# A change to a kernel

A Trainium2 kernel in raw Bass. Each change is traced through the code before it is run; then its result is given, and at the end why.

## The inputs

From the reference program:

~~~python
kernel_name = 'mk_vit_tower_d1_tok_img768_r4_f9647e'
~~~

The reference program's inputs, by name, type and shape:

~~~text
x: float32 [16, 3, 96, 96]
L0_tok_conv_w: float32 [192, 3, 16, 16]
L0_tok_conv_b: float32 [192]
L0_tok_pos_table: float32 [1024, 192]
L0_attn_norm1_w: float32 [192]
L0_attn_in_proj_W: float32 [192, 1025]
L0_attn_conv_w: float32 [640, 4]
L0_attn_conv_b: float32 [640]
L0_attn_dt_bias: float32 [1]
L0_attn_A_log: float32 [1]
L0_attn_D: float32 [1]
L0_attn_ssm_norm_w: float32 [384]
L0_attn_out_proj_W: float32 [384, 192]
L0_attn_norm2_w: float32 [192]
L0_attn_mlp_W1: float32 [192, 768]
L0_attn_mlp_W2: float32 [768, 192]
L0_ffn_Wg: float32 [192, 8]
L0_ffn_W1: float32 [8, 192, 384]
L0_ffn_b1: float32 [8, 384]
L0_ffn_W2: float32 [8, 384, 192]
L0_ffn_b2: float32 [8, 192]
~~~

## The kernel

This version passes the check below. Parts that the changes do not touch are left out, as marked.

~~~python
from contextlib import ExitStack
import concourse.bass as bass
from concourse import mybir
ALU = mybir.AluOpType
ACT = mybir.ActivationFunctionType
F32 = mybir.dt.float32
F32R = mybir.dt.float32r
U32 = mybir.dt.uint32
P = 128
IMAGES, LENGTH = 16, 36
T = IMAGES * LENGTH
D = 192
REST = D - P
PATCH_CHUNKS = 768 // P
INNER = 384
IC = INNER // P
STATE = 128
TAPS = 4
PROJ = 2 * INNER + 2 * STATE + 1
FF = 768
FC = FF // P
EXPERTS = 8
HID = 384
HC = HID // P
EPS = 1e-5
TILES = [(k * P, min(P, T - k * P)) for k in range((T + P - 1) // P)]
NT = len(TILES)
HALF_TILES = [range(0, 2), range(2, NT)]
HALVES = [(0, 2 * P), (2 * P, T - 2 * P)]
PER = 3
GROUP = PER * LENGTH
GROUPS = [(g * GROUP, min(GROUP, T - g * GROUP)) for g in range((T + GROUP - 1) // GROUP)]
NG = len(GROUPS)
FULL = T // GROUP
LAST = T - FULL * GROUP
B_, C_, X0 = 0, 1, 2
CONV_SRC = [3, 4, 0, 1, 2]
PROJ_COL = [INNER + P * s for s in CONV_SRC] + [P * j for j in range(IC)]
NQ = len(CONV_SRC)
ITEMS = [(0, 0), (1, 0), (2, 0), (3, 0), (0, 1), (1, 1), (2, 1), (3, 1)] + \
    [(q, h) for q in range(4, NQ + IC) for h in range(2)]
V_CONVW = 0
V_CONVB = V_CONVW + NQ * TAPS
V_N1A = V_CONVB + NQ
# ... lines 45 to 53 left out
V_ALL = V_WGC + EXPERTS
EXPERT_W1 = 2 * HID
EXPERT_W2 = HC * D
SPREAD = 32 + EXPERTS
def build(nc, patches, posbias, vectors, in_proj, out_proj, mlp1, mlp2, first, second, b2, out):
    with ExitStack() as ctx:
        def sb(name, shape, dt=F32):
            return ctx.enter_context(nc.sbuf_tensor(name, shape, dt))
        def sem(name):
            return ctx.enter_context(nc.semaphore(name))
        bank = [ctx.enter_context(nc.psum_tensor(f"bank{i}", [P, 512], F32)) for i in range(8)]
        TILE_BANK = bank[0:5]
        WORK = bank[5:8]
        TURN = [(bank[0][:, 0:256], bank[1][0:REST, 0:256]), (bank[2][:, 0:320], bank[3][0:REST, 0:320])]
# ... lines 68 to 73 stand in the diff
        def scan_pair(n, m, first_bank, second_bank):
            return first_bank[0:m, n * GROUP:n * GROUP + m] if n < 4 else \
                second_bank[0:m, (n - 4) * GROUP:(n - 4) * GROUP + m]
        pt = sb("pt", [P, PATCH_CHUNKS, T + D])
        pos = sb("pos", [P, NT + 1, D])
        vec = sb("vec", [P, V_ALL])
        w_in = sb("w_in", [P, 2, PROJ])
        w_out = sb("w_out", [P, IC, D])
        w_m1 = sb("w_m1", [P, 2, FF])
        w_m2 = sb("w_m2", [P, FC, D])
        w_e1 = [sb(f"w_e1{s}", [P, EXPERT_W1 + HC]) for s in range(2)]
        w_e2 = [sb(f"w_e2{s}", [P, HC, D]) for s in range(2)]
        b2_sb = sb("b2_sb", [SPREAD, D])
# ... lines 87 to 90 left out
        m1_h = sb("m1_h", [P, 2, FF], F32R)
# ... lines 92 to 95 left out
        e2 = [sb(f"e2{s}", [P, HC, 2, D], F32R) for s in range(2)]
        wg_h = sb("wg_h", [P, 2, EXPERTS], F32R)
        wg_l = sb("wg_l", [P, 2, EXPERTS], F32R)
        b2s = sb("b2s", [SPREAD, 2, D], F32R)
        ident = sb("ident", [P, P])
        upto = sb("upto", [GROUP, GROUP])
        after = sb("after", [GROUP, GROUP])
        skip = sb("skip", [GROUP, GROUP])
        ones = sb("ones", [P, 1])
# ... lines 105 to 115 left out
        ss3 = sb("ss3", [P, NT])
# ... lines 117 to 121 left out
        xraw = sb("xraw", [P, NQ, T])
        hid = sb("hid", [P, FC, T])
        conv = hid[:, 0:NQ, :]
# ... lines 125 to 128 left out
        yz2 = w_in[:, :, :].rearrange("p a n -> p (a n)")[:, 0:IC * T].rearrange("p (c t) -> p c t", c=IC)
# ... lines 130 to 134 left out
        dtv = sb("dtv", [GROUP, NG])
        dt_abs = sb("dt_abs", [GROUP, NG])
        dt_exp = sb("dt_exp", [GROUP, NG])
        dt_ln = sb("dt_ln", [GROUP, NG])
        dt_pos = sb("dt_pos", [GROUP, NG])
        dt = sb("dt", [GROUP, NG])
        exp_a = sb("exp_a", [GROUP, 1])
        da = sb("da", [GROUP, NG])
        da_after, decay, mix = (
            t[0:GROUP, :, :].rearrange("p k n -> p (k n)")[:, 0:NG * GROUP].rearrange("p (g n) -> p g n", g=NG)
            for t in (rows, res, acc))
        xt = xraw[0:GROUP, :, :].rearrange("p q t -> p (q t)")[:, 0:NG * INNER].rearrange(
            "p (g c) -> p g c", g=NG)
        scoreT = rows[0:EXPERTS, :, :].rearrange("e k n -> e (k n)")[:, 0:T]
        cwT = res[0:EXPERTS, :, :].rearrange("e k n -> e (k n)")[:, 0:T]
        gate_rows = nc.dram_tensor("gate_rows", (EXPERTS, T), F32).ap()
        cs = sb("cs", [SPREAD, T], F32R)
# ... lines 152 to 161 left out
        ld_patch = [sem(f"ld_patch{c}") for c in range(PATCH_CHUNKS)]
# ... lines 163 to 168 left out
        pool_own, act_own, dve_own = sem("pool_own"), sem("act_own"), sem("dve_own")
# ... lines 170 to 172 left out
        m1_hi, m1_lo = sem("m1_hi"), sem("m1_lo")
        m2_hi, m2_lo = sem("m2_hi"), sem("m2_lo")
        wg_ready, b2_hi, b2_ready = sem("wg_ready"), sem("b2_hi"), sem("b2_ready")
# ... lines 176 to 178 left out
        base_ready, power_done = sem("base_ready"), sem("power_done")
        xln_done, rows_done = sem("xln_done"), sem("rows_done")
        turned, turned_hi, turned_lo = sem("turned"), sem("turned_hi"), sem("turned_lo")
        proj_done, proj_used = sem("proj_done"), sem("proj_used")
        dtr_done, dtr_read, dtc_done, dt_in, dt_soft = (sem("dtr_done"), sem("dtr_read"), sem("dtc_done"),
# ... lines 184 to 196 stand in the diff
        mlp_done, h1_half, h1_done = sem("mlp_done"), sem("h1_half"), sem("h1_done")
        gate_done, gate_read, score_done = sem("gate_done"), sem("gate_read"), sem("score_done")
        gs_done, gap_done, th_done, cw_done = (sem("gs_done"), sem("gap_done"), sem("th_done"),
                                               sem("cw_done"))
        weight1_done = sem("weight1_done")
        y0_done, y0_half, y0_used = sem("y0_done"), sem("y0_half"), sem("y0_used")
        cwT_done, cwT_hi, cwT_copy, cwT_lo = (sem("cwT_done"), sem("cwT_hi"), sem("cwT_copy"),
                                              sem("cwT_lo"))
# ... lines 205 to 216 stand in the diff
            return -(-(TILES[k][0] + TILES[k][1]) // GROUP)
        block = ctx.enter_context(nc.Block())
        @block.sync
        def _(sp):
            for c in range(PATCH_CHUNKS):
                sp.dma_start(pt[:, c, :], patches[c]).then_inc(ld_patch[c], 16)
                if c == 1:
# ... lines 224 to 230 stand in the diff
            sp.dma_start(b2_sb[32:SPREAD, :], b2).then_inc(ld_b2, 16)
            sp.dma_start(w_m1[:, :, :], mlp1).then_inc(ld_m1, 16)
            sp.dma_start(w_m2[:, :, :], mlp2).then_inc(ld_m2, 16)
            for e in range(2):
                sp.dma_start(w_e1[e][:, :], first[e]).then_inc(ld_e1[e], 16)
                sp.dma_start(w_e2[e][:, :, :], second[e]).then_inc(ld_e2[e], 16)
            sp.wait_ge(up_used, MLP_UPS + UPS + HC)
            sp.dma_start(w_e1[0][:, :], first[2]).then_inc(ld_e1[0], 16)
            sp.wait_ge(cwT_copy, 2)
            sp.dma_start(gate_rows[:, :], cwT).then_inc(st_gate, 16)
# ... lines 241 to 247 left out
            sp.wait_ge(up_used, MLP_UPS + 2 * UPS)
# ... lines 249 to 254 left out
            with sp.Fori(0, PERIODS // 2 - 1) as i:
                for s in range(2):
                    sp.wait_ge(up_used, i * (2 * UPS) + (MLP_UPS + (s + 3) * UPS))
# ... lines 258 to 263 left out
            for k, (t0, m) in enumerate(TILES):
# ... lines 265 to 268 left out
        def _(pool):
            own = [0]
            def link(ins):
                own[0] += 1
                ins.then_inc(pool_own, 1)
                pool.wait_ge(pool_own, own[0])
            g = nc.gpsimd
            def power(t, a, b):
                g.tensor_tensor(t[:, a:b], t[:, a:b], minus_half[:, 0:b - a], ALU.pow).then_inc(power_done, 1)
            link(g.memset(ident[:, :], 0.0))
            g.affine_select(out=ident[:, :], in_=ident[:, :], compare_op=ALU.not_equal, fill=1.0, base=0,
                            pattern=[[-1, P]], channel_multiplier=1).then_inc(consts, 1)
            g.memset(ones[:, :], 1.0).then_inc(consts, 1)
            g.memset(minus_half[:, :], -0.5).then_inc(consts, 1)
            for m, low, high in ((upto, (0, 0), (0, 1)), (after, (-1, -1), (LENGTH - 1, 0))):
                v = m[:, :].rearrange("r (j c) -> r j c", j=PER)
                link(g.memset(m[:, :], 1.0))
                link(g.affine_select(out=v, in_=v, compare_op=ALU.is_ge, fill=0.0, base=low[0],
                                     pattern=[[-LENGTH, PER], [low[1], LENGTH]], channel_multiplier=1))
                g.affine_select(out=v, in_=v, compare_op=ALU.is_ge, fill=0.0, base=high[0],
                                pattern=[[LENGTH, PER], [high[1], LENGTH]],
# ... lines 290 to 292 left out
            g.memset(cs[:, :].bitcast(F32), 0.0).then_inc(zeroed, 1)
            g.memset(b2s[:, :, :].bitcast(F32), 0.0).then_inc(b2_zeroed, 1)
            pool.wait_ge(ld_vec, 16)
            pool.wait_ge(consts, 6)
            g.tensor_scalar(skip[:, :], ident[0:GROUP, 0:GROUP], vec[0:GROUP, V_D:V_D + 1], 0.0, ALU.mult,
                            ALU.add).then_inc(skip_ready, 1)
            for n, tiles in enumerate(HALF_TILES):
                pool.wait_ge(base_ready, n + 1)
                power(ustd, tiles.start, tiles.stop)
            power(rstd, 0, NT)
            pool.wait_ge(power_done, POW_3)
# ... lines 304 to 319 stand in the diff
            for n in range(NG):
                g.tensor_scalar(da_after[:, n, :], after[:, :], da[:, n:n + 1], 0.0, ALU.mult, ALU.add)\
                    .then_inc(da_ready, 1)
            pool.wait_ge(exp_done, 3)
            g.tensor_tensor(decay[:, 0:FULL, :], decay[:, 0:FULL, :],
                            upto[:, :].rearrange("r (a c) -> r a c", a=1).broadcast_to([GROUP, FULL, GROUP]),
                            ALU.mult).then_inc(decay_done, 1)
            g.tensor_tensor(decay[0:LAST, FULL, 0:LAST], decay[0:LAST, FULL, 0:LAST], upto[0:LAST, 0:LAST],
                            ALU.mult).then_inc(decay_done, 1)
            for n, (t0, m) in enumerate(GROUPS):
# ... lines 330 to 346 stand in the diff
                link(g.tensor_scalar(s, s, 1.0 / D, EPS, ALU.mult, ALU.add))
                power(ss4, tiles.start, tiles.stop)
            pool.wait_ge(m2_hi, 1)
            g.tensor_tensor(m2[:, :, 1, :], w_m2[:, :, :], m2[:, :, 0, :].bitcast(F32), ALU.subtract)\
                .then_inc(m2_lo, 1)
# ... lines 352 to 362 left out
            low2(0, 3)
            for n, tiles in enumerate(HALF_TILES):
                pool.wait_ge(base_ready, 3 + n)
                power(rstd, tiles.start, tiles.stop)
            low1(0, w1_at(2))
# ... lines 368 to 374 stand in the diff
            pool.wait_ge(cwT_lo, 1)
            low1(1, w1_at(3))
            low2(0, w2_at(2))
            with pool.Fori(0, PERIODS // 2 - 1) as i:
                for s in range(2):
# ... lines 380 to 383 left out
        def _(act):
            a = nc.scalar
            own = [0]
            def link(ins):
                own[0] += 1
                ins.then_inc(act_own, 1)
                act.wait_ge(act_own, own[0])
            a.preload_act_table_set("natural_log_exp_and_others")
            act.wait_ge(ld_vec, 16)
            a.activation(exp_a[:, :], vec[0:GROUP, V_ALOG:V_ALOG + 1], ACT.Exp).then_inc(a_ready, 1)
            act.wait_ge(ld_in, 16)
            for j, v in enumerate((V_N1A, V_N1C)):
                a.activation(in_h[:, j, :], w_in[:, j, :], ACT.Copy, scale=vec[:, v:v + 1]).then_inc(in_hi, 1)
            act.wait_ge(ld_out, 16)
            for c in range(IC):
                a.activation(out_h[:, c, :], w_out[:, c, :], ACT.Copy,
                             scale=vec[:, V_SSM + c:V_SSM + c + 1]).then_inc(out_hi, 1)
# ... lines 401 to 406 left out
            def take_item(n):
# ... lines 408 to 411 left out
                if q >= NQ:
                    a.activation(zs[:, q - NQ, t0:t0 + m], src, ACT.Silu).then_inc(proj_used, 1)
                    return
                w = V_CONVW + CONV_SRC[q] * TAPS + TAPS - 1
                b = V_CONVB + CONV_SRC[q]
                a.copy(xraw[:, q, t0:t0 + m], src)
                a.activation(conv[:, q, t0:t0 + m], src, ACT.Identity, scale=vec[:, w:w + 1],
                             bias=vec[:, b:b + 1]).then_inc(proj_used, 1)
# ... lines 420 to 426 left out
            for (t0, m), src in zip(HALVES, DT_ROW):
# ... lines 428 to 440 left out
            a.activation(decay[:, 4, :], bank[0][0:GROUP, 0:GROUP], ACT.Exp).then_inc(exp_done, 1)
# ... lines 442 to 444 left out
            def silu(q):
                act.wait_ge(conv_done, q + 1)
                a.activation(conv[:, q, :], conv[:, q, :], ACT.Silu).then_inc(silu_done, 1)
# ... lines 448 to 455 left out
            for n in range(0, NG, 2):
                m = GROUPS[n][1]
                act.wait_ge(xt_done, n + 1)
                a.copy(xt[0:m, n, :], XT[0][0:m, 0:INNER]).then_inc(xt_even, 1)
            a.preload_act_table_set("gelu_and_others")
            for n, (t0, m) in enumerate(GROUPS):
                act.wait_ge(yz_done, n + 1)
                a.activation(yz2[:, :, t0:t0 + m], yz[:, :, t0:t0 + m], ACT.Square).then_inc(yz_sq, 1)
# ... lines 464 to 466 left out
            for k, (t0, m) in enumerate(TILES):
# ... lines 468 to 474 left out
            def gelu(bk, chunk, h, ups, bias):
                t0, m = HALVES[h]
                act.wait_ge(up_done, ups)
                a.activation(hid[:, chunk, t0:t0 + m], bk[:, 0:m], ACT.Gelu, bias=bias)\
                    .then_inc(up_used, 1)
# ... lines 480 to 486 left out
            for n in range(MLP_UPS):
# ... lines 488 to 496 left out
            def expert_gelu(s, j, ups):
                h, c = divmod(j, HC)
                gelu(work(j), s * HC + c, h, ups, w_e1[s][:, EXPERT_W1 + c:EXPERT_W1 + c + 1])
            def expert_high(s, j, before):
                h, c = divmod(j, HC)
                t0, m = HALVES[h]
                if isinstance(before, int) and before == 0:
                    act.wait_ge(up_used, MLP_UPS + j + 1 if h == 0 else MLP_UPS + UPS + j - HC + 1)
                else:
                    act.wait_ge(scaled, before + (j + 1 - UPS))
                a.copy(hid_h[:, s * HC + c, t0:t0 + m], hid[:, s * HC + c, t0:t0 + m]).then_inc(hid_hi, 1)
            turn_high(4)
            for j in range(2 * HC):
                expert_gelu(j // HC, j % HC, MLP_UPS + j + 1)
                if j == 0:
                    turn_high(5)
            expert_high(0, 0, 0)
            act.wait_ge(gate_done, 1)
            for (t0, m), bk in zip(HALVES, (bank[1], bank[4])):
                a.copy(scoreT[:, t0:t0 + m], bk[0:EXPERTS, 0:m]).then_inc(gate_read, 1)
# ... lines 517 to 526 stand in the diff
            act.wait_ge(cwT_done, 1)
            for t0, t1, bk in GATE_T:
                a.copy(cwT[:, t0:t1], bk[0:EXPERTS, 0:t1 - t0]).then_inc(cwT_copy, 1)
            expert_high(1, 0, UPS)
            high1(0, 32)
            expert_high(1, 1, UPS)
            expert_high(1, 2, UPS)
# ... lines 534 to 552 stand in the diff
        def _(dve):
            v = nc.vector
            own = [0]
            def step(ins):
                own[0] += 1
                ins.then_inc(dve_own, 1)
            def link(ins):
                step(ins)
                dve.wait_ge(dve_own, own[0])
            for small in (mv, rstd, ustd, ss3, ss4, dtv, gs):
                step(v.memset(small[:], 1.0))
            dve.wait_ge(ld_vec, 16)
            wg = vec[:, V_WGA:V_ALL].rearrange("p (a e) -> p a e", a=2)
            link(v.tensor_copy(wg_h[:, :, :], wg))
            v.tensor_tensor(wg_l[:, :, :], wg, wg_h[:, :, :].bitcast(F32), ALU.subtract).then_inc(wg_ready, 1)
            for j, (w, r) in enumerate(((V_N1A, P), (V_N1C, REST))):
                dve.wait_ge(in_hi, j + 1)
                v.scalar_tensor_tensor(in_l[0:r, j, :], w_in[0:r, j, :], vec[0:r, w:w + 1],
                                       in_h[0:r, j, :].bitcast(F32), ALU.mult, ALU.subtract).then_inc(in_lo, 1)
            dve.wait_ge(ld_pos, 16)
            link(v.tensor_tensor(pos[:, 0:NT, :], pos[:, 0:NT, :],
                                 pos[:, NT:NT + 1, :].broadcast_to([P, NT, D]), ALU.add))
            def embed(k):
                m = TILES[k][1]
                dve.wait_ge(tok_done, k + 1)
                v.tensor_tensor(h0[0:m, k, :], TILE_BANK[k][0:m, 0:D], pos[0:m, k, :], ALU.add)\
                    .then_inc(h0_done, 1)
            def embed_stats(k, last):
                m = TILES[k][1]
                dve.wait_ge(h0_done, k + 1)
                link(v.bn_stats(stats[0:m, k, :], h0[0:m, k, :]))
                ins = v.bn_aggr(mv[0:m, k, :], stats[0:m, k, :])
                (link if last else step)(ins)
            def embed_base(tiles):
                a, b = tiles.start, tiles.stop
                v.tensor_scalar(ustd[:, a:b], mv[:, a:b, 1], 1.0 + EPS, EPS * EPS, ALU.mult, ALU.add)\
                    .then_inc(base_ready, 1)
            def embed_rows(n):
                dve.wait_ge(power_done, POW_U + n + 1)
                for k in HALF_TILES[n]:
                    m = TILES[k][1]
                    v.tensor_scalar(rows[0:m, k, :], h0[0:m, k, :], mv[0:m, k, 0:1], ustd[0:m, k:k + 1],
                                    ALU.subtract, ALU.mult).then_inc(rows_done, 1)
# ... lines 596 to 608 left out
            embed_base(HALF_TILES[0])
# ... lines 610 to 614 left out
            for k in (3, 4):
                m = TILES[k][1]
                dve.wait_ge(h0_done, k + 1)
                step(v.bn_stats(stats[0:m, k, :], h0[0:m, k, :]))
            turn_low(0)
            dve.wait_ge(dve_own, own[0])
            for k in (3, 4):
                m = TILES[k][1]
                step(v.bn_aggr(mv[0:m, k, :], stats[0:m, k, :]))
            dve.wait_ge(dve_own, own[0])
            link(v.tensor_scalar(rstd[:, :], mv[:, :, 1], EPS, None, ALU.add))
            embed_base(HALF_TILES[1])
            embed_rows(1)
            dve.wait_ge(power_done, POW_X + 1)
            for k, (t0, m) in enumerate(TILES[0:2]):
                v.tensor_scalar(xln[0:m, k, :], h0[0:m, k, :], mv[0:m, k, 0:1], rstd[0:m, k:k + 1],
                                ALU.subtract, ALU.mult).then_inc(xln_done, 1)
            turn_low(1)
            for k in range(2, NT):
                m = TILES[k][1]
                v.tensor_scalar(xln[0:m, k, :], h0[0:m, k, :], mv[0:m, k, 0:1], rstd[0:m, k:k + 1],
                                ALU.subtract, ALU.mult).then_inc(xln_done, 1)
            for c in range(IC):
# ... lines 638 to 675 stand in the diff
                v.scalar_tensor_tensor(mix[0:m, n, 0:m], scan_pair(n, m, bank[4], bank[2]), dt[0:m, n:n + 1],
                                       decay[0:m, n, 0:m], ALU.mult, ALU.mult).then_inc(mix_raw, 1)
            for n in range(1, NG, 2):
                m = GROUPS[n][1]
                dve.wait_ge(xt_done, n + 1)
                v.tensor_copy(xt[0:m, n, :], XT[1][0:m, 0:INNER]).then_inc(xt_odd, 1)
            for n in range(NG + 2):
                if n < NG:
                    t0, m = GROUPS[n]
                    dve.wait_ge(y_done, n + 1)
                    src = work(n)[:, 0:IC * m].rearrange("p (c t) -> p c t", c=IC)
                    v.tensor_tensor(yz[:, :, t0:t0 + m], src, zs[:, :, t0:t0 + m], ALU.mult)\
                        .then_inc(yz_done, 1)
                if 1 <= n <= NG:
                    t0, m = GROUPS[n - 1]
# ... lines 691 to 705 stand in the diff
            def mlp_rows(n):
                dve.wait_ge(power_done, POW_4 + n + 1)
                for k in HALF_TILES[n]:
                    m = TILES[k][1]
                    v.tensor_scalar(rows[0:m, k, :], res[0:m, k, :], ss4[0:m, k:k + 1], None, ALU.mult)\
# ... lines 711 to 720 left out
            def split_hidden(n):
                h, c = divmod(n, FC)
                t0, m = HALVES[h]
                dve.wait_ge(up_used, n + 1)
                link(v.tensor_copy(hid_h[:, c, t0:t0 + m], hid[:, c, t0:t0 + m]))
                v.tensor_tensor(hid_l[:, c, t0:t0 + m], hid[:, c, t0:t0 + m],
                                hid_h[:, c, t0:t0 + m].bitcast(F32), ALU.subtract).then_inc(hid_split, 1)
            for n in range(MLP_UPS):
# ... lines 729 to 731 left out
            def second_residual(k):
                m = TILES[k][1]
                dve.wait_ge(mlp_done, k + 1)
                v.tensor_tensor(acc[0:m, k, :], TILE_BANK[k][0:m, 0:D], h0[0:m, k, :], ALU.add)\
                    .then_inc(h1_half, 1)
                dve.wait_ge(h1_half, k + 1)
                v.tensor_tensor(acc[0:m, k, :], TILE_BANK[k][0:m, D:2 * D], acc[0:m, k, :], ALU.add)\
                    .then_inc(h1_done, 1)
                dve.wait_ge(h1_done, k + 1)
                link(v.bn_stats(stats[0:m, k, :], acc[0:m, k, :]))
                link(v.bn_aggr(mv[0:m, k, :], stats[0:m, k, :]))
            def second_base(tiles):
                a, b = tiles.start, tiles.stop
                v.tensor_scalar(rstd[:, a:b], mv[:, a:b, 1], EPS, None, ALU.add).then_inc(base_ready, 1)
            def expert_rows(n):
                dve.wait_ge(power_done, POW_2 + n + 1)
                for k in HALF_TILES[n]:
                    m = TILES[k][1]
                    v.tensor_scalar(rows[0:m, k, :], acc[0:m, k, :], mv[0:m, k, 0:1], rstd[0:m, k:k + 1],
                                    ALU.subtract, ALU.mult).then_inc(rows_done, 1)
            second_residual(0)
            second_residual(1)
            second_base(HALF_TILES[0])
# ... lines 755 to 759 left out
            second_base(HALF_TILES[1])
            expert_rows(1)
            turn_low(5)
            def weigh(e, s, j, before):
# ... lines 764 to 771 left out
                dve.wait_ge(up_used, before + (MLP_UPS + j + 1))
                v.tensor_tensor(hid[:, s * HC + c, t0:t0 + m], hid[:, s * HC + c, t0:t0 + m], weight,
                                ALU.mult).then_inc(scaled, 1)
            def expert_low(s, j, before):
                h, c = divmod(j, HC)
                t0, m = HALVES[h]
                dve.wait_ge(hid_hi, before + (j + 1))
                v.tensor_tensor(hid_l[:, s * HC + c, t0:t0 + m], hid[:, s * HC + c, t0:t0 + m],
                                hid_h[:, s * HC + c, t0:t0 + m].bitcast(F32), ALU.subtract)\
                    .then_inc(hid_split, 1)
# ... lines 782 to 790 left out
            for k in range(NT):
                step(v.max(top[:, k, :], gs[:, k, :]))
            dve.wait_ge(dve_own, own[0])
            v.tensor_tensor(gap[:, :], top[:, :, 0], top[:, :, 1], ALU.subtract).then_inc(gap_done, 1)
            for k in range(NT):
                step(v.max_index(top_i[:, k, :], top[:, k, :], gs[:, k, :]))
            dve.wait_ge(dve_own, own[0])
            step(v.tensor_copy(top_f[:, :, :], top_i[:, :, 0:2]))
            dve.wait_ge(th_done, 1)
            step(v.tensor_scalar(prob[:, :, 0], th[:, :], 0.5, 0.5, ALU.mult, ALU.add))
            step(v.tensor_scalar(prob[:, :, 1], th[:, :], -0.5, 0.5, ALU.mult, ALU.add))
            dve.wait_ge(dve_own, own[0] - 2)
            dve.wait_ge(consts, 6)
            link(v.tensor_tensor(chosen[:, :, :, :].rearrange("p k j e -> p (k j) e"),
# ... lines 805 to 808 left out
            expert_low(0, 2, 0)
            link(v.tensor_tensor(share[:, :, :, :].rearrange("p k j e -> p (k j) e"),
                                 chosen[:, :, :, :].rearrange("p k j e -> p (k j) e"),
                                 prob[:, :, :].rearrange("p k (j a) -> p (k j) a", a=1).broadcast_to(
                                     [P, 2 * NT, EXPERTS]), ALU.mult))
            v.tensor_tensor(cw[:, :, :], share[:, :, 0, :], share[:, :, 1, :], ALU.add).then_inc(cw_done, 1)
            for j in range(HC, UPS):
                expert_low(0, j, 0)
# ... lines 817 to 819 left out
            def combine(k):
                m = TILES[k][1]
                dve.wait_ge(y0_done, k + 1)
                dve.wait_ge(cw_done, 1)
                v.scalar_tensor_tensor(acc[0:m, k, :], TILE_BANK[k][0:m, 0:D], cw[0:m, k, 0:1],
                                       acc[0:m, k, :], ALU.mult, ALU.add).then_inc(y0_half, 1)
            def combine_rest(k):
                m = TILES[k][1]
                dve.wait_ge(y0_half, k + 1)
                v.scalar_tensor_tensor(acc[0:m, k, :], TILE_BANK[k][0:m, D:2 * D], cw[0:m, k, 0:1],
                                       acc[0:m, k, :], ALU.mult, ALU.add).then_inc(y0_used, 1)
            combine(0)
            expert_low(1, 0, UPS)
            combine_rest(0)
            combine(1)
            expert_low(1, 1, UPS)
            combine_rest(1)
            expert_low(1, 2, UPS)
            combine(2)
            expert_low(1, 3, UPS)
            combine_rest(2)
            combine(3)
            expert_low(1, 4, UPS)
            combine_rest(3)
            combine(4)
# ... lines 845 to 855 stand in the diff
            expert(3, 1, 3 * UPS)
            dve.wait_ge(ld_cb, 16 * (EXPERTS - 4))
            with dve.Fori(0, PERIODS // 2 - 1) as i:
                for s in range(2):
                    expert(i * 2 + (s + 4), s, i * (2 * UPS) + (s + 4) * UPS)
            for k, (t0, m) in enumerate(TILES):
                dve.wait_ge(moe_done, k + 1)
                v.tensor_tensor(acc[0:m, k, :], TILE_BANK[k][0:m, 0:D], acc[0:m, k, :], ALU.add)\
                    .then_inc(sum_half, 1)
                dve.wait_ge(sum_half, k + 1)
                v.tensor_tensor(acc[0:m, k, :], TILE_BANK[k][0:m, D:2 * D], acc[0:m, k, :], ALU.add)\
                    .then_inc(sum_done, 1)
        @block.tensor
        def _(pe):
            mm = nc.tensor.matmul
            turn_to = nc.tensor.transpose
            for c in range(PATCH_CHUNKS):
                pe.wait_ge(ld_patch[c], 16)
                for k, (t0, m) in enumerate(TILES):
                    ins = mm(TILE_BANK[k][0:m, 0:D], pt[:, c, t0:t0 + m], pt[:, c, T:T + D],
                             start=(c == 0), stop=(c == PATCH_CHUNKS - 1))
                    if c == PATCH_CHUNKS - 1:
                        ins.then_inc(tok_done, 1)
            def turn(n):
                at0, width = HALVES[n % 2]
                toA, toB = TURN[n % 2]
                for k in HALF_TILES[n % 2]:
                    t0, m = TILES[k]
                    at = t0 - at0
                    pe.wait_ge(rows_done, NT * (n // 2) + k + 1)
                    turn_to(toA[:, at:at + m], rows[0:m, k, 0:P], ident[0:m, 0:m])
                    ins = turn_to(toB[:, at:at + m], rows[0:m, k, P:D], ident[0:m, 0:m])
                ins.then_inc(turned, 1)
            def product192(dst, w_h, w_l, c0, n, t0, m):
                wah, wch = w_h[:, 0, c0:c0 + n], w_h[:, 1, c0:c0 + n]
                wal, wcl = w_l[:, 0, c0:c0 + n], w_l[0:REST, 1, c0:c0 + n]
                mm(dst, wah, xa_h[:, t0:t0 + m], start=True, stop=False)
                mm(dst, wah, xa_l[:, t0:t0 + m], start=False, stop=False)
                mm(dst, wal, xa_h[:, t0:t0 + m], start=False, stop=False)
                mm(dst, wch, xc[:, t0:t0 + m], start=False, stop=False)
                return mm(dst, wcl, xc[0:REST, t0:t0 + m], start=False, stop=True)
            def item(n):
                q, h = ITEMS[n]
                t0, m = HALVES[h]
                if n >= 4:
                    pe.wait_ge(proj_used, n - 3)
# ... lines 902 to 906 left out
            item(0)
            item(1)
            turn(1)
            item(2)
            item(3)
            pe.wait_ge(turned_lo, 4)
            item(4)
            item(5)
            for (t0, m), dst in zip(HALVES, DT_ROW):
                ins = product192(dst, in_h, in_l, PROJ - 1, 1, t0, m)
            ins.then_inc(dtr_done, 1)
            item(6)
            item(7)
            pe.wait_ge(dtr_read, 2)
            for n, (t0, m) in enumerate(GROUPS):
                ins = mm(DT_COL[0:m, n:n + 1], dt_row[:, t0:t0 + m], ones[0:1, :], start=True, stop=True)
            ins.then_inc(dtc_done, 1)
            item(8)
            item(9)
            item(10)
            item(11)
            for n, (t0, m) in enumerate(GROUPS):
                pe.wait_ge(da_ready, n + 1)
                ins = mm(scan_pair(n, m, bank[3], bank[0]), da_after[0:m, n, 0:m], upto[0:m, 0:m],
                         start=True, stop=True)
                if n in (3, NG - 1):
                    ins.then_inc(seg_done, 1)
            item(12)
            item(13)
            pe.wait_ge(silu_done, 2)
            for n, (t0, m) in enumerate(GROUPS):
                ins = mm(scan_pair(n, m, bank[4], bank[2]), conv[:, B_, t0:t0 + m], conv[:, C_, t0:t0 + m],
                         start=True, stop=True)
                if n in (3, NG - 1):
                    ins.then_inc(g_done, 1)
            item(14)
            item(15)
            pe.wait_ge(silu_done, NQ)
            pe.wait_ge(exp_done, 3)
            for n, (t0, m) in enumerate(GROUPS):
                if n >= 2:
                    pe.wait_ge(xt_odd if n % 2 else xt_even, n // 2)
                for c in range(IC):
                    ins = turn_to(XT[n % 2][0:m, c * P:(c + 1) * P], conv[:, X0 + c, t0:t0 + m], ident[:, :])
                ins.then_inc(xt_done, 1)
            def mixed(n):
                t0, m = GROUPS[n]
                pe.wait_ge(xt_odd if n % 2 else xt_even, n // 2 + 1)
                pe.wait_ge(mix_done, n + 1)
                if n >= 3:
                    pe.wait_ge(yz_done, n - 2)
                for c in range(IC):
# ... lines 959 to 972 stand in the diff
                    mm(dst, yz_h[:, c, t0:t0 + m], out_h[:, c, :], start=(c == 0), stop=False)
                    mm(dst, yz_h[:, c, t0:t0 + m], out_l[:, c, :], start=False, stop=False)
                    ins = mm(dst, yz_l[:, c, t0:t0 + m], out_h[:, c, :], start=False, stop=(c == IC - 1))
                ins.then_inc(out_done, 1)
            pe.wait_ge(proj_used, len(ITEMS))
            for n in range(4):
                mixed(n)
            pe.wait_ge(xt_even, NG // 2)
# ... lines 981 to 997 stand in the diff
                t0, m = TILES[k]
                both, high = TILE_BANK[k][0:m, 0:2 * D], TILE_BANK[k][0:m, 0:D]
                for c in range(chunks):
                    pair = w[:, c, :, :].rearrange("p a n -> p (a n)")
                    mm(both, hid_h[:, chunk0 + c, t0:t0 + m], pair, start=start and c == 0, stop=False)
                    ins = mm(high, hid_l[:, chunk0 + c, t0:t0 + m], w[:, c, 0, :], start=False,
# ... lines 1004 to 1007 left out
            for n in range(MLP_UPS):
# ... lines 1009 to 1014 left out
                if n >= 3:
                    pe.wait_ge(up_used, n - 2)
                product192(work(n)[:, 0:m], m1_h, m1_l, c * P, P, t0, m).then_inc(up_done, 1)
            pe.wait_ge(m2_lo, 1)
            for k in range(NT):
                if k == NT - 1:
                    turn(4)
                pe.wait_ge(hid_split, FC if k in HALF_TILES[0] else 2 * FC)
# ... lines 1023 to 1026 left out
            def up(s, j, before):
                h, c = divmod(j, HC)
                t0, m = HALVES[h]
                pe.wait_ge(up_used, before + (MLP_UPS + j - 2))
# ... lines 1031 to 1034 left out
            gate(0, bank[1])
            for j in range(HC):
                up(0, j, 0)
            turn(5)
            for j in range(HC):
                up(1, j, HC)
            pe.wait_ge(turned_lo, 12)
            gate(1, bank[4]).then_inc(gate_done, 1)
            up(0, HC, HC)
            pe.wait_ge(gate_read, 2)
            for k, (t0, m) in enumerate(TILES):
                ins = turn_to(bank[0][0:m, k * EXPERTS:(k + 1) * EXPERTS], scoreT[:, t0:t0 + m],
                              ident[0:EXPERTS, 0:EXPERTS])
            ins.then_inc(score_done, 1)
            for j in range(HC + 1, UPS):
                up(0, j, HC)
            for j in range(HC, UPS):
                up(1, j, UPS)
            pe.wait_ge(cw_done, 1)
            for k, (t0, m) in enumerate(TILES):
# ... lines 1055 to 1061 stand in the diff
                    ins = mm(bk[:, t0 - h0:t0 - h0 + m], cw[0:m, k, 1:2].broadcast_to([m, P]),
                             ident[0:m, 0:m], start=True, stop=True)
            ins.then_inc(weight1_done, 1)
            def up_all(s, before, split):
                pe.wait_ge(ex_lo, split)
                for j in range(UPS):
                    up(s, j, before)
            def down_all(s, before, split, start=False, stop=False, done=None):
                pe.wait_ge(ex_lo, split)
                for k in range(NT):
                    if k in (0, HALF_TILES[1].start):
                        pe.wait_ge(hid_split, before + (MLP_UPS + (HC if k == 0 else UPS)))
                    if start and done is None:
                        pe.wait_ge(y0_used, k + 1)
                    ins = down(k, e2[s], HC, s * HC, start, stop)
# ... lines 1077 to 1085 left out
            for k, (t0, m) in enumerate(TILES):
                mm(TILE_BANK[k][0:m, 0:2 * D], cs[:, t0:t0 + m], b2s[:, :, :].rearrange("e a n -> e (a n)"),
# ... lines 1088 to 1090 left out
            with pe.Fori(0, PERIODS // 2 - 1) as i:
# ... lines 1092 to 1095 left out
def _position_ids():
# ... lines 1097 to 1100 left out
    at = np.searchsorted(boundaries, frac, side="right")
    return (at[:, None] * side + at).reshape(-1)
def kernel(**inputs):
# ... lines 1104 to 1106 left out
    x = {n: np.asarray(a) for n, a in inputs.items()}
# ... lines 1108 to 1114 left out
    patches = x["x"].reshape(IMAGES, 3, 6, 16, 6, 16).transpose(1, 3, 5, 0, 2, 4)
    patches = patches.reshape(PATCH_CHUNKS, P, T)
# ... lines 1117 to 1153 left out
~~~

## The check

Each version is built for the chip and then run in the instruction-level simulator with its race detector on. The run must end, and the outputs must be finite and agree with the reference within bounds. A version can fail by a data race, a semaphore race, a deadlock, NaN or inf, wrong values, a read of memory that it has not written, or a refusal by the build. The simulator fills memory that was never written with NaN and refuses most reads of bytes that still belong to an earlier tile.

## Change 1, to the kernel above

~~~diff
--- before.py
+++ after.py
@@ -68,6 +68,7 @@
         PROJ_RING = [bank[5], bank[6], bank[7], bank[1]]
         DT_ROW = [bank[4][0:1, 0:256], bank[0][0:1, 0:320]]
         DT_COL = bank[2]
+        SUMS = [bank[5], bank[6]]
         XT = [bank[0], bank[3]]
         WEIGHT1 = [bank[5], bank[6]]
         GATE_T = [(0, 512, bank[3]), (512, T, bank[4])]
@@ -184,13 +185,13 @@
                                                         sem("dt_in"), sem("dt_soft"))
         a_ready, da_in, da_ready = sem("a_ready"), sem("da_in"), sem("da_ready")
         seg_done, exp_done, decay_done = sem("seg_done"), sem("exp_done"), sem("decay_done")
-        conv_done = sem("conv_done")
+        tapped, conv_done = sem("tapped"), sem("conv_done")
         silu_done = sem("silu_done")
         g_done, mix_raw, mix_done = sem("g_done"), sem("mix_raw"), sem("mix_done")
         xt_done, xt_even, xt_odd = sem("xt_done"), sem("xt_even"), sem("xt_odd")
         y_done, yz_done, yz_hi, yz_lo = sem("y_done"), sem("yz_done"), sem("yz_hi"), sem("yz_lo")
         yz_sq, yz_sum = sem("yz_sq"), sem("yz_sum")
-        ss3_sum, ss3_base = sem("ss3_sum"), sem("ss3_base")
+        ss3_sum, ss3_most, ss3_base = sem("ss3_sum"), sem("ss3_most"), sem("ss3_base")
         out_done, res_done, ss4_done = sem("out_done"), sem("res_done"), sem("ss4_done")
         up_done, up_used = sem("up_done"), sem("up_used")
         scaled, hid_hi, hid_split = sem("scaled"), sem("hid_hi"), sem("hid_split")
@@ -205,12 +206,13 @@
         moe_done, sum_half, sum_done = sem("moe_done"), sem("sum_half"), sem("sum_done")
         MLP_UPS = 2 * FC
         UPS = 2 * HC
+        LAG = 2
         PERIODS = EXPERTS - 2
         def w1_at(e):
             return 1 if isinstance(e, int) and e == 0 else e * 2
         def w2_at(e):
             return 2 * e + 2 if isinstance(e, int) and e == EXPERTS - 1 else e * 2 + 3
-        POW_U, POW_X, POW_3, POW_4, POW_2 = 0, 2, 3, 3 + NT, 3 + NT + 2
+        POW_U, POW_X, POW_3, POW_4, POW_2 = 0, 2, 3, 5, 7
         def work(n):
             return WORK[n % len(WORK)]
         def covering(k):
@@ -224,7 +226,7 @@
                     sp.dma_start(vec[:, :], vectors).then_inc(ld_vec, 16)
                 if c == 2:
                     sp.dma_start(w_in[:, :, :], in_proj).then_inc(ld_in, 16)
-                if c == 4:
+                if c == PATCH_CHUNKS - 1:
                     sp.dma_start(pos[:, :, :], posbias).then_inc(ld_pos, 16)
             sp.dma_start(w_out[:, :, :], out_proj).then_inc(ld_out, 16)
             sp.dma_start(b2_sb[0:EXPERTS, :], b2).then_inc(ld_b2, 16)
@@ -304,16 +306,17 @@
             pool.wait_ge(ld_b2, 32)
             pool.wait_ge(b2_zeroed, 1)
             for row in (0, 32):
-                g.tensor_copy(b2s[row:row + EXPERTS, 0, :], b2_sb[row:row + EXPERTS, :]).then_inc(b2_hi, 1)
+                g.tensor_scalar(b2s[row:row + EXPERTS, 0, :], b2_sb[row:row + EXPERTS, :], 1.0, 0.0, ALU.mult,
+                                ALU.add).then_inc(b2_hi, 1)
             pool.wait_ge(b2_hi, 2)
             g.tensor_tensor(b2s[0:EXPERTS, 1, :], b2_sb[0:EXPERTS, :], b2s[0:EXPERTS, 0, :].bitcast(F32),
                             ALU.subtract).then_inc(b2_ready, 1)
             pool.wait_ge(ld_m1, 16)
             for j, col in enumerate((V_N2A, V_N2C)):
                 n2 = vec[:, col:col + 1]
+                g.tensor_scalar(m1_h[:, j, :], w_m1[:, j, :], n2, 0.0, ALU.mult, ALU.add).then_inc(m1_hi, 1)
+                pool.wait_ge(m1_hi, j + 1)
                 link(g.tensor_scalar(w_m1[:, j, :], w_m1[:, j, :], n2, 0.0, ALU.mult, ALU.add))
-                g.tensor_copy(m1_h[:, j, :], w_m1[:, j, :]).then_inc(m1_hi, 1)
-                pool.wait_ge(m1_hi, j + 1)
                 g.tensor_tensor(m1_l[:, j, :], w_m1[:, j, :], m1_h[:, j, :].bitcast(F32), ALU.subtract)\
                     .then_inc(m1_lo, 1)
             pool.wait_ge(da_in, 1)
@@ -330,17 +333,18 @@
                 pool.wait_ge(mix_raw, n + 1)
                 g.tensor_tensor(mix[0:m, n, 0:m], mix[0:m, n, 0:m], skip[0:m, 0:m], ALU.add)\
                     .then_inc(mix_done, 1)
-            for n in range(NG + 1):
-                if n < NG:
-                    t0, m = GROUPS[n]
-                    pool.wait_ge(yz_sq, n + 1)
-                    total = yz2[:, 0, t0:t0 + m]
-                    link(g.tensor_tensor(total, total, yz2[:, 1, t0:t0 + m], ALU.add))
-                    g.tensor_tensor(total, total, yz2[:, 2, t0:t0 + m], ALU.add).then_inc(yz_sum, 1)
-                for k in range(NT):
-                    if covering(k) + 1 == n or (n == NG and covering(k) == NG):
-                        pool.wait_ge(ss3_base, k + 1)
-                        power(ss3, k, k + 1)
+            for n in range(NG):
+                t0, m = GROUPS[n]
+                pool.wait_ge(yz_sq, n + 1)
+                total = yz2[:, 0, t0:t0 + m]
+                link(g.tensor_tensor(total, total, yz2[:, 1, t0:t0 + m], ALU.add))
+                g.tensor_tensor(total, total, yz2[:, 2, t0:t0 + m], ALU.add).then_inc(yz_sum, 1)
+                if n == NG - 2:
+                    pool.wait_ge(ss3_base, 1)
+                    power(ss3, 0, 2)
+            pool.wait_ge(ss3_most, 1)
+            pool.wait_ge(ss3_base, 2)
+            power(ss3, 2, NT)
             for n, tiles in enumerate(HALF_TILES):
                 pool.wait_ge(ss4_done, tiles.stop)
                 s = ss4[:, tiles.start:tiles.stop]
@@ -368,7 +372,7 @@
             low2(1, w2_at(1))
             pool.wait_ge(zeroed, 1)
             pool.wait_ge(cwT_copy, 2)
-            g.tensor_copy(cs[0:EXPERTS, :], cwT).then_inc(cwT_hi, 1)
+            g.tensor_scalar(cs[0:EXPERTS, :], cwT, 1.0, 0.0, ALU.mult, ALU.add).then_inc(cwT_hi, 1)
             pool.wait_ge(cwT_hi, 1)
             g.tensor_tensor(cs[32:SPREAD, :], cwT, cs[0:EXPERTS, :].bitcast(F32), ALU.subtract)\
                 .then_inc(cwT_lo, 1)
@@ -517,10 +521,10 @@
             expert_high(0, 1, 0)
             expert_gelu(0, HC, MLP_UPS + UPS + 1)
             expert_high(0, 2, 0)
-            for j in range(1, HC):
-                expert_gelu(0, HC + j, MLP_UPS + UPS + j + 1)
+            expert_gelu(0, HC + 1, MLP_UPS + UPS + 2)
             act.wait_ge(gap_done, 1)
             a.activation(th[:, :], gap[:, :], ACT.Tanh, scale=0.5).then_inc(th_done, 1)
+            expert_gelu(0, HC + 2, MLP_UPS + UPS + 3)
             for j in range(HC):
                 expert_gelu(1, HC + j, MLP_UPS + UPS + HC + j + 1)
                 expert_high(0, HC + j, 0)
@@ -534,19 +538,21 @@
             high2(1, 16)
             for j in range(HC, UPS):
                 expert_high(1, j, UPS)
-            def expert(s, before, loads1, loads2):
-                for j in range(UPS + 1):
+            def expert(s, before, loads1, loads2, lag=LAG):
+                for j in range(UPS + lag):
                     if j < UPS:
                         expert_gelu(s, j, before + (MLP_UPS + j + 1))
-                    if j:
-                        expert_high(s, j - 1, before)
+                    if j >= lag:
+                        expert_high(s, j - lag, before)
                     if j == 2 and loads1 is not None:
                         high1(1 - s, loads1)
                     if j == 4:
                         high2(s, loads2)
-            with act.Fori(0, PERIODS // 2 - 1) as i:
+            expert(0, 2 * UPS, 48, 32, UPS - 1)
+            expert(1, 3 * UPS, 48, 32)
+            with act.Fori(0, PERIODS // 2 - 2) as i:
                 for s in range(2):
-                    expert(s, i * (2 * UPS) + (s + 2) * UPS, i * 16 + (32 if s == 0 else 48), i * 16 + 32)
+                    expert(s, i * (2 * UPS) + (s + 4) * UPS, i * 16 + (48 if s == 0 else 64), i * 16 + 48)
             expert(0, PERIODS * UPS, 16 * (EXPERTS // 2), 16 * (EXPERTS // 2))
             expert(1, (EXPERTS - 1) * UPS, None, 16 * (EXPERTS // 2))
         @block.vector
@@ -638,38 +644,42 @@
                 dve.wait_ge(out_hi, c + 1)
                 v.scalar_tensor_tensor(out_l[:, c, :], w_out[:, c, :], vec[:, V_SSM + c:V_SSM + c + 1],
                                        out_h[:, c, :].bitcast(F32), ALU.mult, ALU.subtract).then_inc(out_lo, 1)
-            def taps(qs, items):
-                for k in range(1, TAPS):
-                    for q, item in zip(qs, items):
-                        cv = conv[:, q, :].rearrange("p (i l) -> p i l", i=IMAGES)
-                        xv = xraw[:, q, :].rearrange("p (i l) -> p i l", i=IMAGES)
-                        w = V_CONVW + CONV_SRC[q] * TAPS + TAPS - 1 - k
-                        if k == 1:
-                            dve.wait_ge(proj_used, item)
-                        else:
-                            dve.wait_ge(dve_own, own[0] - (len(qs) - 1))
-                        ins = v.scalar_tensor_tensor(cv[:, :, k:], xv[:, :, 0:LENGTH - k], vec[:, w:w + 1],
-                                                     cv[:, :, k:], ALU.mult, ALU.add)
-                        if k < TAPS - 1:
-                            step(ins)
-                        else:
-                            ins.then_inc(conv_done, 1)
-                            if q != qs[-1]:
-                                dve.wait_ge(dve_own, own[0])
-            taps((B_, C_), (5, 6))
+            def tap(qs, items, k):
+                for n, (q, item) in enumerate(zip(qs, items)):
+                    cv = conv[:, q, :].rearrange("p (i l) -> p i l", i=IMAGES)
+                    xv = xraw[:, q, :].rearrange("p (i l) -> p i l", i=IMAGES)
+                    w = V_CONVW + CONV_SRC[q] * TAPS + TAPS - 1 - k
+                    if k == 1:
+                        dve.wait_ge(proj_used, item)
+                    else:
+                        dve.wait_ge(tapped, tap_count[q])
+                    ins = v.scalar_tensor_tensor(cv[:, :, k:], xv[:, :, 0:LENGTH - k], vec[:, w:w + 1],
+                                                 cv[:, :, k:], ALU.mult, ALU.add)
+                    if k < TAPS - 1:
+                        ins.then_inc(tapped, 1)
+                        tap_count[NQ] += 1
+                        tap_count[q] = tap_count[NQ]
+                    else:
+                        ins.then_inc(conv_done, 1)
+            tap_count = [0] * (NQ + 1)
+            tap((B_, C_), (5, 6), 1)
+            tap((B_, C_), (5, 6), 2)
             dve.wait_ge(dtc_done, 1)
             link(v.tensor_scalar(dtv[:, 0:FULL], DT_COL[0:GROUP, 0:FULL], vec[0:GROUP, V_DTB:V_DTB + 1], None,
                                  ALU.add))
             v.tensor_scalar(dtv[0:LAST, FULL:NG], DT_COL[0:LAST, FULL:NG], vec[0:LAST, V_DTB:V_DTB + 1], None,
                             ALU.add).then_inc(dt_in, 1)
+            tap((B_, C_), (5, 6), 3)
             dve.wait_ge(dt_in, 1)
             link(v.tensor_scalar(dt_pos[:, :], dtv[:, :], 0.0, None, ALU.max))
             dve.wait_ge(dt_soft, 1)
             link(v.tensor_tensor(dt[:, :], dt_pos[:, :], dt_ln[:, :], ALU.add))
             dve.wait_ge(a_ready, 1)
             v.tensor_scalar(da[:, :], dt[:, :], exp_a[:, 0:1], -1.0, ALU.mult, ALU.mult).then_inc(da_in, 1)
-            taps((X0, X0 + 1), (7, 8))
-            taps((X0 + 2,), (10,))
+            for k in range(1, TAPS):
+                tap((X0, X0 + 1), (7, 8), k)
+            for k in range(1, TAPS):
+                tap((X0 + 2,), (10,), k)
             for n, (t0, m) in enumerate(GROUPS):
                 dve.wait_ge(g_done, 1 if n < 4 else 2)
                 dve.wait_ge(decay_done, 2 if n == FULL else 1)
@@ -691,15 +701,19 @@
                     dve.wait_ge(yz_hi, n)
                     v.tensor_tensor(yz_l[:, :, t0:t0 + m], yz[:, :, t0:t0 + m],
                                     yz_h[:, :, t0:t0 + m].bitcast(F32), ALU.subtract).then_inc(yz_lo, 1)
-                for k in range(NT):
-                    if covering(k) + 1 == n:
-                        m = TILES[k][1]
-                        dve.wait_ge(ss3_sum, k + 1)
-                        v.tensor_scalar(ss3[0:m, k:k + 1], TILE_BANK[k][0:m, 0:1], 1.0 / INNER, EPS, ALU.mult,
-                                        ALU.add).then_inc(ss3_base, 1)
+                if n == NG - 1:
+                    dve.wait_ge(ss3_sum, 1)
+                    v.tensor_scalar(ss3[:, 0:2], SUMS[0][:, 0:2], 1.0 / INNER, EPS, ALU.mult, ALU.add)\
+                        .then_inc(ss3_base, 1)
+            dve.wait_ge(ss3_sum, 2)
+            v.tensor_scalar(ss3[:, 2:NT - 1], SUMS[1][:, 0:NT - 3], 1.0 / INNER, EPS, ALU.mult, ALU.add)\
+                .then_inc(ss3_most, 1)
+            m = TILES[-1][1]
+            v.tensor_scalar(ss3[0:m, NT - 1:NT], SUMS[1][0:m, NT - 3:NT - 2], 1.0 / INNER, EPS, ALU.mult,
+                            ALU.add).then_inc(ss3_base, 1)
             def residual(k):
                 m = TILES[k][1]
-                dve.wait_ge(power_done, POW_3 + k + 1)
+                dve.wait_ge(power_done, POW_3 + (1 if k in HALF_TILES[0] else 2))
                 dve.wait_ge(out_done, k + 1)
                 v.scalar_tensor_tensor(res[0:m, k, :], TILE_BANK[k][0:m, 0:D], ss3[0:m, k:k + 1],
                                        xln[0:m, k, :], ALU.mult, ALU.add).then_inc(res_done, 1)
@@ -845,11 +859,11 @@
             expert_low(1, 5, UPS)
             combine_rest(4)
             def expert(e, s, before):
-                for j in range(UPS + 1):
+                for j in range(UPS + LAG):
                     if j < UPS:
                         weigh(e, s, j, before)
-                    if j:
-                        expert_low(s, j - 1, before)
+                    if j >= LAG:
+                        expert_low(s, j - LAG, before)
             dve.wait_ge(ld_cb2, 16)
             expert(2, 0, 2 * UPS)
             dve.wait_ge(ld_cb3, 16)
@@ -959,14 +973,15 @@
                     ins = mm(work(n)[:, c * m:(c + 1) * m], xt[0:m, n, c * P:(c + 1) * P],
                              mix[0:m, n, 0:m], start=True, stop=True)
                 ins.then_inc(y_done, 1)
-            def square_sum(k):
-                t0, m = TILES[k]
-                pe.wait_ge(yz_sum, covering(k))
-                mm(TILE_BANK[k][0:m, 0:1], yz2[:, 0, t0:t0 + m], ones[:, :], start=True, stop=True)\
-                    .then_inc(ss3_sum, 1)
+            def square_sums(n):
+                pe.wait_ge(yz_done, n + 4)
+                for at, k in enumerate(HALF_TILES[n]):
+                    t0, m = TILES[k]
+                    pe.wait_ge(yz_sum, covering(k))
+                    ins = mm(SUMS[n][0:m, at:at + 1], yz2[:, 0, t0:t0 + m], ones[:, :], start=True, stop=True)
+                ins.then_inc(ss3_sum, 1)
             def output(k):
                 t0, m = TILES[k]
-                pe.wait_ge(ss3_base, k + 1)
                 pe.wait_ge(yz_lo, covering(k))
                 dst = TILE_BANK[k][0:m, 0:D]
                 for c in range(IC):
@@ -981,17 +996,14 @@
             pe.wait_ge(xt_odd, NG // 2)
             pe.wait_ge(mix_raw, NG)
             pe.wait_ge(out_lo, IC)
-            square_sum(0)
+            output(0)
             mixed(4)
-            output(0)
-            square_sum(1)
+            output(1)
+            square_sums(0)
             mixed(5)
-            output(1)
-            square_sum(2)
-            square_sum(3)
             output(2)
-            square_sum(4)
             output(3)
+            square_sums(1)
             turn(2)
             output(4)
             def down(k, w, chunks, chunk0, start, stop):
@@ -1055,7 +1067,7 @@
                 at, _, bk = GATE_T[t0 // 512]
                 ins = turn_to(bk[0:EXPERTS, t0 - at:t0 - at + m], cw[0:m, k, :], ident[0:m, 0:m])
             ins.then_inc(cwT_done, 1)
-            pe.wait_ge(up_used, MLP_UPS + 2 * UPS)
+            pe.wait_ge(up_used, MLP_UPS + 2 * UPS - 1)
             for (h0, _), bk, tiles in zip(HALVES, WEIGHT1, HALF_TILES):
                 for k in tiles:
                     t0, m = TILES[k]
~~~

### Trace

1. Hunks in order.
   - `SUMS = [bank[5], bank[6]]` is new.
   - Semaphores `tapped` and `ss3_most` are new.
   - `LAG = 2` is added. `POW_4` and `POW_2` become 5 and 7.
   - SP: the `pos` load moves behind patch chunk 5.
   - Pool: `b2s`, `m1_h` and `cs` are written by `tensor_scalar`. The powers of `ss3` become two calls.
   - ACT: `th` moves ahead of one gelu. `expert` gets a lag. Experts 2 and 3 are peeled, and the `Fori` covers 4 and 5.
   - DVE: `taps` becomes `tap` on `tapped`. The `ss3` base comes from `SUMS` in three instructions. `residual` waits on half-tile powers. `expert` uses `LAG`.
   - PE: `square_sums(n)` goes to banks 5/6. `output` loses its `ss3_base` wait. The calls are reordered. The wait before WEIGHT1 falls by one.

2. Constants: T=576, NT=5, GROUP=108, NG=6, HC=3, UPS=6, MLP_UPS=12, PERIODS=6. `covering` gives 2, 3, 4, 5, 6.

3. Power counts: ustd gives 2, rstd 3, ss3 5, ss4 7, rstd again 9. These agree with POW_3=3, POW_4=5, POW_2=7. `residual` waits for 4 for tiles 0 and 1, and 5 for the others. Closed.

4. Does `square_sums` overwrite live data in banks 5 and 6? `work(3)` is bank 5. It is read by the DVE product that gives yz_done 4, and `square_sums(0)` waits for `n + 4` = 4. `work(4)` is bank 6, and `square_sums(1)` waits for 5. `mixed(5)` uses bank 7. Each matmul is a single start/stop group in its own column, and the Trainium skill's PSUM page says `first_mm` clears bits, not data, so earlier columns keep their values. DVE reads columns 0:2 of bank 5, columns 0:2 of bank 6, and column 2 on 64 partitions for tile 4. All of these are written. Closed.

5. Can the order around ss3 stall? Pool at n=4 waits for ss3_base 1, which DVE gives at n=5 after y_done 6. PE reaches `mixed(5)` after `output(0)` (yz_lo 2), `output(1)` (yz_lo 3) and `square_sums(0)` (yz_sum 3, from Pool n=2). None of these needs Pool beyond n=2. DVE then waits for ss3_sum 2, which needs yz_sum 6 from Pool n=5, and that is now free to run. No cycle. The MLP ups reuse banks 5 and 6 after rows_done, which follows the ss4 power. Pool issues that power after waiting for ss3_most 1 and ss3_base 2, so the DVE reads are ordered before it.

6. `output(k)` without ss3_base: its bank no longer holds a sum. Banks 0 to 4 are released by xt_even 3, xt_odd 3, mix_raw 6 and proj_used 16. Closed.

7. `tap` counts: B and C at k=1 give 1 and 2. At k=2 they wait for 1 and 2 and give 3 and 4. At k=3 they wait for 3 and 4. X0 and X0+1 give 5 and 6, then 7 and 8. The last channel gives 9 and 10. Each wait names the previous write of the same channel. Tap 3 now stands behind dtc_done. The ACT `silu` helper is defined after the decay exp, which itself depends on `da_in`, so no early silu is skipped over. Closed.

8. Pool `m1_h`: it reads `w_m1`, then m1_hi is waited for, then `w_m1` is scaled in place under `link`, and then the difference is taken. Correct order. The `b2s` and `cs` forms multiply by 1.0 and add 0.0 on SBUF operands, which keeps the value.

9. WEIGHT1 wait: 12 + 12 - 1 = 23. The 24th up is `up(1, 5)` in `work(5)` = bank 7. Banks 5 and 6 held ups 22 and 23. Expert 2's `up` at j=2 (bank 7) waits for 12+12+2-2 = 24. Closed.

10. `th` move: ACT waits for gap_done after up 20. PE has issued `score_done` before up 20, and its later ups do not gate the score. DVE lines 782 to 790 are left out, but the printed neighbours show no need for gelu 21. No fault is shown.

11. Lag: ACT at lag 2 runs g0 g1 g2 h0 g3 h1, and DVE runs w0 w1 w2 l0. h0 needs w0, and l0 needs h0, so this progresses. For expert 2, ACT has lag 5, so h0 follows g5. PE's up j=5 needs only up_used for the gelus 0..2, so DVE waiting at l0 blocks nothing that ACT needs before h0.

12. Load counts of the peeled ACT experts. Removed: `i * 16 + (32 if s == 0 else 48)`. At i=0, s=0 (expert 2) that gives `high1(1, 32)`. At i=0, s=1 (expert 3) it gives `high1(0, 48)`. At i=1, s=0 (expert 4) it gives `high1(1, 48)`. Added: `expert(0, 2 * UPS, 48, 32, UPS - 1)`, so expert 2 now calls `high1(1, 48)`. The others agree: expert 3 has 48/32, experts 4 and 5 have 48/64 with loads2 48, and expert 6 has 64. Only expert 2's loads1 moved, from 32 to 48.

13. What does 48 on slot 1 mean? `ld_e1[1]` gains 16 per load: first[1] gives 16, first[3] 32, first[5] 48, first[7] 64. The earlier `high1(0, 32)` for expert 2 in slot 0, after `first[0]` and `first[2]`, fits this mapping. The body of `high1` is left out, but its second argument tracks these counts at every call. So expert 2's call now waits for the third load of slot 1, where expert 3's weights (the second) are wanted.

14. Can that third load arrive? SP's loop waits for `up_used` at `i * (2 * UPS) + (MLP_UPS + (s + 3) * UPS)`. At i=0, s=0 that is 30, and at i=0, s=1 it is 36. The third slot 1 load belongs to the s=1 trip. Its lines are left out, but four odd experts and the final wait of 64 leave no spare load before it. `up_used` reaches 36 only after all six gelus of expert 3. ACT calls `high1(1, 48)` at j=2 of expert 2, after gelu 2, with up_used = 24 + 3 = 27. Expert 3's gelus stand behind it on the same queue. Even the SP wait for 30 is not met.

15. Where the others stop: PE may issue a few more ups and then waits for up_used past 27. DVE waits for hid_hi of expert 2, which ACT issues after j=5. Pool, SP and PE have no other path to ld_e1[1] = 48. The cycle is ACT → SP load → up_used → ACT.

16. Weighing: the half-tile sums, taps, power counts and WEIGHT1 wait close. Expert 2's load count of 48 is a wait that cannot be met on any schedule, and it comes before any output is formed. The forecast is a hang.

Verdict before the run: it deadlocks (chance of passing: 4 in 100).

### Result

The version deadlocked.

~~~text
DeadlockException: Deadlock detected!
simulate(): machine quiescent with 28 timeline(s) still parked — deadlock:
  core 0 I-1124: parked on SemWait { wait: SyncWait { sync_type: semaphore, id: 188, ant_name: Some("hid_hi"), wait_mode: sem_ge_imm, wait_value: Some(13), wait_reg: None }, receive_overhead_ns: 7 }
  core 0 I-2021: parked on SemWait { wait: SyncWait { sync_type: semaphore, id: 141, ant_name: Some("ex_lo"), wait_mode: sem_ge_imm, wait_value: Some(6), wait_reg: None }, receive_overhead_ns: 12 }
  core 0 I-2325: parked on SemWait { wait: SyncWait { sync_type: semaphore, id: 186, ant_name: Some("up_used"), wait_mode: sem_ge_reg, wait_value: None, wait_reg: Some("SP_tmp_94") }, receive_overhead_ns: 0 }
  core 0 I-277: parked on SemWait { wait: SyncWait { sync_type: semaphore, id: 140, ant_name: Some("ex_hi"), wait_mode: sem_ge_imm, wait_value: Some(6), wait_reg: None }, receive_overhead_ns: 35 }
[cut]
~~~

## Trying a fix

Steps 12 to 15 found it: expert 2's `high1` waits for load count 48 on slot 1. The printed `ex_hi` 6 equals w1_at(3), expert 3's split; `hid_hi` 13 is 12 plus expert 2's first copy. Both likely stand behind that wait. The message is cut.

~~~diff
--- before.py
+++ after.py
@@ -549,5 +549,5 @@
                     if j == 4:
                         high2(s, loads2)
-            expert(0, 2 * UPS, 48, 32, UPS - 1)
+            expert(0, 2 * UPS, 32, 32, UPS - 1)
             expert(1, 3 * UPS, 48, 32)
             with act.Fori(0, PERIODS // 2 - 2) as i:
~~~

Expert 3's first weights are the second load of slot 1, count 32, which needs no gelu of expert 3, so ACT can go on and feed Pool, PE and DVE. The other peeled and looped counts match the old formula. The risk left is a race in the late experts, where lag 5 and lag 2 move gelus ahead of the `hid_h` copies; the printed order gives each its own column range, so it weighs little. Chance of passing: 92 in 100.

The patched version passed the check.

The pass confirms that 32 on slot 1 is enough; the patched version was not run on a chip. The patch cures the fault: `high1` now waits for the load it reads, and no order beyond that is added. It gives up no part of the change, so lag 5 for expert 2 stays. That the second load needs no gelu of expert 3 was a guess at SP's left-out lines; the pass bears it out, since ACT queues those gelus behind the wait for 32. No run tested the other hunks alone.

## Why change 1 failed

A count that a wait names must be reachable by increments that do not themselves depend on work queued behind the wait. Here, by the printed waits and by what they imply about the left-out load lines, 48 on `ld_e1[1]` needs a load that SP issues only after gelus which ACT has queued behind `high1`.

Before the change, one formula in the loop, `i * 16 + (32 if s == 0 else 48)`, gave experts 2 to 5 their counts, so expert 2 got 32.

A chip would hang too; the Trainium skill's hang page names an unsatisfiable set of semaphore waits as a cause (not run).

The trace in hindsight. The trace's forecast and its cause were right. Step 12 decided it, and step 14's numbers recount correctly. Step 15 is false about PE: expert 2's last `up`, j=5, waits for 12 + 12 + 5 - 2 = 27, which is reached, so PE can issue all six ups and then likely parks on `ex_lo` 6, not on `up_used` past 27. The cycle it names stands. Steps 12 to 14 rested partly on left-out lines: the body of `high1` and SP's load lines. The patched version's 32 and the parked `hid_hi` 13 settle both as far as this fault needs. Step 10 also leaned on left-out DVE lines; the patched version keeps that moved `th`, the half-tile sums, the `tap` counts and the WEIGHT1 wait, so those doubts close for the simulator only.

To carry over. When trips are peeled from a loop whose arguments depend on the trip or the slot, evaluate every old argument per expert and compare it with the new literal. For each changed load count, find which load brings the semaphore there and whether that load waits on work queued behind the waiter.
